# A change to a kernel

A Trainium2 kernel in raw Bass. Each change is traced through the code before it is run; then its result is given, and at the end why.

## The inputs

The reference program's inputs, by name, type and shape:

~~~text
dense_ctx: float32 [512, 16]
ids: int32 [512, 39]
tbl_0: float32 [1000, 16]
tbl_1: float32 [1000, 16]
tbl_2: float32 [1250, 16]
tbl_3: float32 [1000, 16]
tbl_4: float32 [1250, 16]
tbl_5: float32 [12500, 16]
tbl_6: float32 [12500, 16]
tbl_7: float32 [1250, 16]
tbl_8: float32 [125000, 16]
tbl_9: float32 [1000, 16]
tbl_10: float32 [125000, 16]
tbl_11: float32 [12500, 16]
tbl_12: float32 [12500, 16]
tbl_13: float32 [125000, 16]
tbl_14: float32 [1250, 16]
tbl_15: float32 [1000, 16]
tbl_16: float32 [125000, 16]
tbl_17: float32 [1250, 16]
tbl_18: float32 [12500, 16]
tbl_19: float32 [1250, 16]
tbl_20: float32 [125000, 16]
tbl_21: float32 [1000, 16]
tbl_22: float32 [12500, 16]
tbl_23: float32 [125000, 16]
tbl_24: float32 [1000, 16]
tbl_25: float32 [1000, 16]
tbl_26: float32 [12500, 16]
tbl_27: float32 [12500, 16]
tbl_28: float32 [1250, 16]
tbl_29: float32 [12500, 16]
tbl_30: float32 [12500, 16]
tbl_31: float32 [12500, 16]
tbl_32: float32 [125000, 16]
tbl_33: float32 [12500, 16]
tbl_34: float32 [1250, 16]
tbl_35: float32 [125000, 16]
tbl_36: float32 [1000, 16]
tbl_37: float32 [1250, 16]
tbl_38: float32 [12500, 16]
W_top1: float32 [400, 512]
b_top1: float32 [512]
W_top2: float32 [512, 256]
b_top2: float32 [256]
W_top3: float32 [256, 1]
L0_rec_f0: float32 [1521, 128]
L0_rec_f1: float32 [4992, 128]
L0_rec_f2: float32 [4992, 128]
~~~

## The kernel

This version passes the check below.

~~~python
import concourse.bass as bass
from concourse import mybir
from contextlib import ExitStack
B, F0, D, M = 512, 39, 16, 128
CH = 128
NCH = B // CH
TB = 128 // D
TPC = CH // TB
POS = CH * D
FP = F0 + 1
NS = (F0 + 1) // 2
SPT = 3
NK = -(-NS // SPT)
PAIR_ROWS = [F0 * len(range(k, NS, NK)) for k in range(NK)]
FACTOR_START = [-NK * j % F0 for j in range(SPT)]
PER = SPT * F0 + NK - 1
LATE = 7
NG = POS // 512
GT = TPC // NG
GB = CH // NG
GROUPS = [list(range(f, min(f + 4, F0))) for f in range(0, F0, 4)]
NQ = len(GROUPS)
RING = 5
ACT_Q = [0, 2, 3, 5, 6, 8]
DVE_Q = [q for q in range(NQ) if q not in ACT_Q]
NA = len(ACT_Q)
PRODS = 3
GRAM_AFTER = 8
STEPS = [("scale", [1, 0]), ("scale", [4]), ("add", [2, 3]), ("add", [5]), ("scale", [7]),
         ("add", [6]), ("scale", [9]), ("add", [8])]
NSTEPS = len(STEPS)
def step_of(q):
    return next(i for i, (_, used) in enumerate(STEPS) if q in used)
def step_before(i):
    earlier = [n for n in range(i) if STEPS[n][0] == STEPS[i][0]]
    return earlier[-1] + 1 if earlier else 0
EVENTS = [(0, "x0P", NG - 1), (0, "x0T", 0), (0, "layer3", 0), (1, "mlp1", 0), (2, "mlp2", 0),
          (3, "mlp3", 0), (5, "layer1", 0), (6, "x0P", 0), (9, "layer1", 1), (10, "x0P", 1), (13, "layer1", 2),
          (14, "x0P", 2), (15, "rows", 2),
          (15, "layer1", 3)]
VPAIRS = 3
VPAIRS_AFTER, FIRST_VPAIRS_AFTER = {1: 0, 5: 1, 9: 2, 13: 3}, {3: 0, 5: 1, 9: 2, 13: 3}
PPAIRS_AFTER = {3: (0, 3, 6), 4: (0, 6, 7), 6: (1, 3, 5), 7: (1, 5, 7), 10: (2, 3, 5), 11: (2, 5, 7), 14: (3, 3, 7)}
PPAIRS = NK - VPAIRS
GATHERS = [10, 5, 3, 0, 0, 8, 1, 1, 1, 8, 1, 1, 0, 0, 0, 0]
FIRST_GATHERS = [2, 4, 3, 0, 0, 9, 2, 1, 1, 9, 2, 1, 1, 4, 0, 0]
assert sum(GATHERS) == sum(FIRST_GATHERS) == F0
FIRST_EVENTS = [(0, "x0P", NG - 1), (0, "rows", 1), (1, "x0T", 0)] + [e for e in EVENTS if e[0] > 0]
TAIL = ["layer3", "mlp1", "mlp2", "mlp3"]
X0T_USES = D // 4
PROLOGUE = [("x0T", 0)] + [("x0P", g) for g in range(NG - 1)] + [("layer1", g) for g in range(NG)]
def zero(c):
    return isinstance(c, int) and c == 0
PROLOGUE_LAYER1 = D // 4 + NG - 1
def uses_of(what):
    return {"x0T": X0T_USES, "rows": 0}.get(what, 1)
def events(first, last):
    out, n = [], 0
    for tile, what, g in FIRST_EVENTS if first else EVENTS:
        if (first and what in TAIL) or (last and what not in TAIL and (what, g) != ("x0P", NG - 1)):
            continue
        out.append((tile, what, g, n))
        n += uses_of(what)
    return out, n
USES = events(False, False)[1]
USES0 = sum(uses_of(what) for what, _ in PROLOGUE)
BASE = USES0 + events(True, False)[1] - USES
assert USES % 2 == 0 and BASE > 0
def layer1_use(c, g):
    if zero(c):
        return (PROLOGUE_LAYER1 + g, 0)
    n = BASE - USES + next(n for _, what, group, n in events(False, False)[0] if (what, group) == ("layer1", g))
    assert n >= 0
    return (n, c)
def bank_of(use):
    return use[0] % 2
def filled(use):
    return use[1] * USES + (use[0] + 1)
def free_before(use):
    return use[1] * (USES // 2) + use[0] // 2
def taken_out(use):
    return use[1] * (USES // 2) + (use[0] // 2 + 1)
def build(nc, t):
    fp32, fp32r, i32, u32 = mybir.dt.float32, mybir.dt.float32r, mybir.dt.int32, mybir.dt.uint32
    ALU, ACT, AX = mybir.AluOpType, mybir.ActivationFunctionType, mybir.AxisListType
    ctx = ExitStack()
    with ctx:
        def sb(name, shape, dt=fp32):
            return ctx.enter_context(nc.sbuf_tensor(name, shape, dt))
        def sem(name):
            return ctx.enter_context(nc.semaphore(name))
        row_ids = sb("row_ids", [CH, 2, F0], i32)
        rows1 = sb("rows1", [CH, F0, D])
        rows = sb("rows", [CH, PER, D])
        x0per = sb("x0per", [PER, CH, D])
        factor = sb("factor", [SPT * F0, 2, 512])
        pairs = sb("pairs", [SPT * F0, 2, NK, 512])
        x0pos = sb("x0pos", [128, TPC, FP])
        x0diag = sb("x0diag", [128, 2, GT, TB, FP])
        x1h = sb("x1h", [M, POS], fp32r)
        x1l = sb("x1l", [M, POS], fp32r)
        w1 = sb("w1", [SPT * F0, NK, M])
        w2h = sb("w2h", [M, F0, M], fp32r)
        w2l = sb("w2l", [M, F0, M], fp32r)
        w3 = sb("w3", [M, F0, M])
        prod = sb("prod", [128, PRODS, 512])
        scaled = sb("scaled", [128, 2, 512])
        added = sb("added", [128, 2, 512])
        both = sb("both", [128, 512])
        x2 = sb("x2", [128, GT, M])
        gram = sb("gram", [M, FP, CH])
        w2raw = gram[:, 0:F0, :]
        periods = rows[:, 0:SPT * F0, :].rearrange("p (j f) d -> p j f d", f=F0)
        EARLY_F, LATE_F = slice(0, F0 - LATE), slice(F0 - LATE, F0)
        w1t = prod[0:SPT * F0, 0:2, :].rearrange("p a n -> p (a n)")[:, 0:NK * M].rearrange("p (k m) -> p k m", m=M)
        sum1 = sb("sum1", [M, NCH, CH])
        sum2 = sb("sum2", [M, CH])
        s3 = sb("s3", [M, CH])
        denseT = sb("denseT", [D, B])
        wt1 = sb("wt1", [128, 3, 512])
        wt1d = sb("wt1d", [D, 512])
        bt1 = sb("bt1", [128, 4])
        wt2 = sb("wt2", [128, 4, 256])
        bt2 = sb("bt2", [128, 2])
        wt3 = sb("wt3", [128, 2])
        h1 = sb("h1", [128, 4, CH])
        h2 = sb("h2", [128, 2, CH])
        y = sb("y", [1, B])
        ident = sb("ident", [128, 128])
        rowmask = sb("rowmask", [128, TB])
        ybank = [ctx.enter_context(nc.psum_tensor(f"ybank{i}", [128, 512], fp32)) for i in range(RING)]
        aux = [ctx.enter_context(nc.psum_tensor(f"aux{i}", [128, 512], fp32)) for i in range(2)]
        gbank = ctx.enter_context(nc.psum_tensor("gbank", [128, 512], fp32))
        w1_in, w2_in, w3_in, top_in = sem("w1_in"), sem("w2_in"), sem("w3_in"), sem("top_in")
        ids_in = sem("ids_in")
        next_ids_in = sem("next_ids_in")
        early_in, late_in = sem("early_in"), sem("late_in")
        rows_copied = sem("rows_copied")
        const_step = sem("const_step")
        w1_step = sem("w1_step")
        x0per_ready = sem("x0per_ready")
        factor_in = [sem("factor_in0"), sem("factor_in1")]
        shifted_in = [[sem(f"shifted_in{p}_{k}") for k in range(NK)] for p in range(2)]
        ppairs_ready = sem("ppairs_ready")
        vpairs_ready = sem("vpairs_ready")
        x0pos_ready = sem("x0pos_ready")
        diag_ready = sem("diag_ready")
        w2h_ready, w2l_ready = sem("w2h_ready"), sem("w2l_ready")
        x1h_ready = sem("x1h_ready")
        x1_ready = sem("x1_ready")
        y_ready = sem("y_ready")
        prod_ready = sem("prod_ready")
        acc_step = sem("acc_step")
        joined = sem("joined")
        folded = sem("folded")
        vfolded = sem("vfolded")
        x2_ready = sem("x2_ready")
        gram_ready = sem("gram_ready")
        gram_drained = sem("gram_drained")
        aux_full = sem("aux_full")
        aux_drained = [sem("aux_drained0"), sem("aux_drained1")]
        out_done = sem("out_done")
        CONSTS = 6
        block = ctx.enter_context(nc.Block())
        def multiplied(c, g, k):
            if zero(c):
                return vpairs_ready, g * NK + k + 1
            if k < VPAIRS:
                return vpairs_ready, c * (NG * VPAIRS) + (NG * (NK - VPAIRS) + g * VPAIRS + k + 1)
            return ppairs_ready, c * (NG * PPAIRS) + ((g - NG) * PPAIRS + k - VPAIRS + 1)
        def slot_count(c, g, dmas):
            return c * (NG // 2 * 16 * dmas) + (g // 2 + 1) * 16 * dmas
        @block.sync
        def _(sp):
            sp.dma_start(row_ids[:, 0, :], t["ids"][0:CH, :]).then_inc(ids_in, 16)
            sp.dma_start(w1[:], t["w1a"]).then_inc(w1_in, 16)
            sp.dma_start(w1t[:, 1:NK, :], t["w1b"][:, 1:NK, :]).then_inc(w1_in, 16)
            sp.dma_start(w1t[F0:, 0, :], t["w1b"][F0:, 0, :]).then_inc(w1_in, 16)
            sp.dma_start(row_ids[:, 1, :], t["ids"][CH:2 * CH, :]).then_inc(next_ids_in, 16)
            def shift(c, g):
                if g == 0:
                    sp.wait_ge(x0per_ready, c + 1)
                if g >= 2:
                    sp.wait_ge(aux_full, filled(layer1_use(c, g - 2)))
                elif not zero(c):
                    sp.wait_ge(x1_ready, c * NG + (g - 1))
                for j, start in enumerate(FACTOR_START):
                    sp.dma_start(factor[j * F0:(j + 1) * F0, g % 2, :],
                                 x0per[start:start + F0, g * GB:(g + 1) * GB, :].rearrange("p b d -> p (b d)")
                                 ).then_inc(factor_in[g % 2], 16)
                for k in range(1, NK):
                    sp.dma_start(pairs[0:PAIR_ROWS[k], g % 2, k, :],
                                 x0per[k:k + PAIR_ROWS[k], g * GB:(g + 1) * GB, :].rearrange("p b d -> p (b d)")
                                 ).then_inc(shifted_in[g % 2][k], 16)
            def next_ids(c):
                sp.wait_ge(rows_copied, c)
                sp.dma_start(row_ids[:, 1, :], t["ids"][bass.ds(c * CH, CH), :]).then_inc(next_ids_in, 16)
            for g in range(NG):
                shift(0, g)
            with sp.Fori(1, NCH - 1) as c:
                for g in range(NG):
                    if g == 0:
                        next_ids(c + 1)
                    shift(c, g)
            for g in range(NG):
                shift(NCH - 1, g)
            last_use = (BASE + events(False, True)[1] + len(TAIL) - 1, NCH - 1)
            sp.wait_ge(aux_drained[bank_of(last_use)], taken_out(last_use))
            sp.dma_start(t["out"].rearrange("b o -> o b"), y[:]).then_inc(out_done, 16)
            sp.wait_ge(out_done, 16)
        @block.gpsimd
        def _(pool):
            def gather(slot, features):
                for f in features:
                    nc.gpsimd.indirect_dma_start(
                        rows1[:, f, :], None, t["tables"][f],
                        bass.IndirectOffsetOnAxis(ap=row_ids[:, slot, f:f + 1].bitcast(u32), axis=0)
                        ).then_inc(early_in if f < F0 - LATE else late_in, 16)
            def multiply_pairs(c, g, start, stop):
                if start == VPAIRS:
                    pool.wait_ge(factor_in[g % 2], slot_count(c, g, SPT))
                for k in range(start, stop):
                    n = PAIR_ROWS[k]
                    pool.wait_ge(shifted_in[g % 2][k], slot_count(c, g, 1))
                    nc.gpsimd.tensor_tensor(pairs[0:n, g % 2, k, :], pairs[0:n, g % 2, k, :], factor[0:n, g % 2, :],
                                            ALU.mult).then_inc(ppairs_ready, 1)
            def spread_x0(c, g):
                if not zero(c) or g >= 2:
                    pool.wait_ge(gram_ready, c * TPC + ((g - 1) * GT + TPC))
                pool.wait_ge(x0pos_ready, c * NG + (g + 1))
                for i in range(GT):
                    last = nc.gpsimd.tensor_tensor(
                        x0diag[:, g % 2, i, :, :], x0pos[:, g * GT + i, :].unsqueeze(1).broadcast_to([128, TB, FP]),
                        rowmask[:].unsqueeze(2).broadcast_to([128, TB, FP]), ALU.mult)
                last.then_inc(diag_ready, 1)
            def fold(c, tt):
                slot = tt % 2
                done = c * TPC + tt
                pool.wait_ge(acc_step, c * (TPC * NSTEPS) + (tt + 2) * NSTEPS)
                nc.gpsimd.tensor_tensor(both[:], scaled[:, slot, :], added[:, slot, :], ALU.add).then_inc(joined, 1)
                pool.wait_ge(joined, done + 3)
                nc.gpsimd.tensor_tensor(both[:, 0:256], both[:, 0:256], both[:, 256:512], ALU.add).then_inc(folded, 1)
                pool.wait_ge(folded, done + 1)
                pool.wait_ge(gram_ready, done + (TPC - GT + 1))
                nc.gpsimd.tensor_tensor(x2[:, tt % GT, :], both[:, 0:128], both[:, 128:256],
                                        ALU.add).then_inc(x2_ready, 1)
            pool.sem_inc(joined, 2)
            pool.wait_ge(ids_in, 16)
            gather(0, range(F0))
            nc.gpsimd.memset(ident[:], 0.0).then_inc(const_step, 1)
            nc.gpsimd.memset(rowmask[:], 1.0).then_inc(const_step, 1)
            nc.gpsimd.memset(x0pos[:, :, F0:FP], 1.0).then_inc(const_step, 1)
            pool.wait_ge(const_step, 3)
            nc.gpsimd.affine_select(out=ident[:], in_=ident[:], compare_op=ALU.not_equal, fill=1.0, base=0,
                                    pattern=[[-1, 128]], channel_multiplier=1).then_inc(const_step, 1)
            nc.gpsimd.affine_select(out=rowmask[:], in_=rowmask[:], compare_op=ALU.is_ge, fill=0.0, base=0,
                                    pattern=[[-D, TB]], channel_multiplier=1).then_inc(const_step, 1)
            pool.wait_ge(const_step, 5)
            nc.gpsimd.affine_select(out=rowmask[:], in_=rowmask[:], compare_op=ALU.is_ge, fill=0.0, base=D - 1,
                                    pattern=[[D, TB]], channel_multiplier=-1).then_inc(const_step, 1)
            pool.wait_ge(const_step, CONSTS)
            pool.wait_ge(next_ids_in, 16)
            pool.wait_ge(rows_copied, 1)
            gather(1, range(F0))
            spread_x0(0, 0)
            def chunk(c, gathers, last):
                for tt in range(TPC - 1 if last else TPC):
                    g, i = tt // GT, tt % GT
                    if tt == 0 and gathers[tt]:
                        pool.wait_ge(next_ids_in, c * 16 + 32)
                        pool.wait_ge(rows_copied, c + 2)
                    fold(c, tt)
                    if i == 0 and g + 1 < NG:
                        spread_x0(c, g + 1)
                    elif i == 0 and not last:
                        spread_x0(c + 1, 0)
                    if tt in PPAIRS_AFTER and not last:
                        multiply_pairs(c + 1, *PPAIRS_AFTER[tt])
                    if gathers[tt]:
                        gather(1, range(sum(gathers[:tt]), sum(gathers[:tt + 1])))
            chunk(0, FIRST_GATHERS, False)
            with pool.Fori(1, NCH - 2) as c:
                chunk(c, GATHERS, False)
            chunk(NCH - 2, [0] * TPC, False)
            chunk(NCH - 1, [0] * TPC, True)
        @block.tensor
        def _(pe):
            def take_aux(use):
                if not (zero(use[1]) and use[0] < 2):
                    pe.wait_ge(aux_drained[bank_of(use)], free_before(use))
                return aux[bank_of(use)]
            def wait_use(use):
                pe.wait_ge(aux_drained[bank_of(use)], taken_out(use))
            def x0_transposed(c, g, use):
                pe.wait_ge(rows_copied, c + 1)
                for u in range(X0T_USES):
                    bank = take_aux((use[0] + u, use[1]))
                    for j in range(4):
                        last = nc.tensor.transpose(bank[0:PER, j * CH:(j + 1) * CH],
                                                   rows[:, :, 4 * u + j], ident[:])
                    last.then_inc(aux_full, 1)
            def wait_positions(c, use):
                pe.wait_ge(x0per_ready, c + 1)
                pe.wait_ge(aux_drained[bank_of(use)], free_before(use))
            def x0_positions(c, g, use):
                for i in range(GT):
                    tt = g * GT + i
                    last = nc.tensor.transpose(
                        aux[bank_of(use)][:, i * FP:i * FP + F0],
                        x0per[0:F0, tt * TB:(tt + 1) * TB, :].rearrange("p b d -> p (b d)"), ident[0:F0, 0:F0])
                last.then_inc(aux_full, 1)
            def layer1(c, g, use):
                bank = take_aux(use)
                for k, n in enumerate(PAIR_ROWS):
                    pe.wait_ge(*multiplied(c, g, k))
                    last = nc.tensor.matmul(bank[:], w1[0:n, k, :], pairs[0:n, g % 2, k, :],
                                            start=(k == 0), stop=(k == NK - 1))
                last.then_inc(aux_full, 1)
            def gram_product(c, tt):
                g, i = tt // GT, tt % GT
                if i == 0:
                    pe.wait_ge(diag_ready, c * NG + (g + 1))
                pe.wait_ge(x2_ready, c * TPC + (tt + 1))
                pe.wait_ge(gram_drained, c * TPC + (tt + 1))
                nc.tensor.matmul(gbank[:, 0:TB * FP], x2[:, i, :],
                                 x0diag[:, g % 2, i, :, :].rearrange("p r f -> p (r f)"),
                                 start=True, stop=True).then_inc(gram_ready, 1)
            def tile(c, tt):
                if tt % GT == 0:
                    pe.wait_ge(x1_ready, c * NG + (tt // GT + 1))
                for q, feats in enumerate(GROUPS):
                    before, back = (q - RING, 1) if q >= RING else (q - RING + NQ, 0)
                    if before in ACT_Q:
                        pe.wait_ge(prod_ready, c * (TPC * NA) + ((tt + back) * NA + ACT_Q.index(before) + 1))
                    else:
                        pe.wait_ge(acc_step, c * (TPC * NSTEPS) + ((tt + back) * NSTEPS + step_of(before) + 1))
                    n = len(feats) * M
                    out = ybank[q % RING][:, 0:n]
                    pos = slice(tt * 128, (tt + 1) * 128)
                    high = w2h[:, feats[0]:feats[-1] + 1, :].rearrange("p f m -> p (f m)")
                    low = w2l[:, feats[0]:feats[-1] + 1, :].rearrange("p f m -> p (f m)")
                    nc.tensor.matmul(out, x1h[:, pos], high, start=True, stop=False)
                    nc.tensor.matmul(out, x1h[:, pos], low, start=False, stop=False)
                    nc.tensor.matmul(out, x1l[:, pos], high, start=False, stop=True).then_inc(y_ready, 1)
                    if q == GRAM_AFTER and not (zero(c) and tt == 0):
                        gram_product(c, tt - 1)
            def layer3(c, g, use):
                pe.wait_ge(gram_drained, (c + 1) * TPC + 1)
                bank = take_aux(use)
                for f in range(F0):
                    last = nc.tensor.matmul(bank[:, 0:CH], w3[:, f, :], gram[:, f, :],
                                            start=(f == 0), stop=(f == F0 - 1))
                last.then_inc(aux_full, 1)
            def mlp1_start(c, use):
                bank = take_aux(use)
                for i in range(4):
                    cols = slice(i * 128, (i + 1) * 128)
                    nc.tensor.matmul(bank[:, cols], wt1[:, 0, cols],
                                     sum1[:, bass.ds(c, 1), :].rearrange("p c b -> p (c b)"), start=(i == 0), stop=False)
                    nc.tensor.matmul(bank[:, cols], wt1d[:, cols], denseT[:, bass.ds(c * CH, CH)],
                                     start=False, stop=False)
            def mlp1_rest(c, use, before):
                wait_use(before)
                bank = aux[bank_of(use)]
                for i in range(4):
                    cols = slice(i * 128, (i + 1) * 128)
                    nc.tensor.matmul(bank[:, cols], wt1[:, 1, cols], sum2[:], start=False, stop=False)
                    last = nc.tensor.matmul(bank[:, cols], wt1[:, 2, cols], s3[:], start=False, stop=(i == 3))
                last.then_inc(aux_full, 1)
            def mlp1(c, g, use, before):
                mlp1_start(c, use)
                mlp1_rest(c, use, before)
            def mlp2(c, g, use, before):
                wait_use(before)
                bank = take_aux(use)
                for i in range(2):
                    for k in range(4):
                        last = nc.tensor.matmul(bank[:, i * CH:(i + 1) * CH], wt2[:, k, i * 128:(i + 1) * 128],
                                                h1[:, k, :], start=(k == 0), stop=(k == 3))
                last.then_inc(aux_full, 1)
            def mlp3(c, g, use, before):
                wait_use(before)
                bank = take_aux(use)
                for k in range(2):
                    last = nc.tensor.matmul(bank[0:1, 0:CH], wt3[:, k:k + 1], h2[:, k, :],
                                            start=(k == 0), stop=(k == 1))
                last.then_inc(aux_full, 1)
            prep = {"x0T": x0_transposed, "x0P": x0_positions, "layer1": layer1}
            mlp = {"mlp1": mlp1, "mlp2": mlp2, "mlp3": mlp3}
            def keep_busy(matmuls):
                for _ in range(matmuls):
                    nc.tensor.matmul(gbank[:], w1[:, 0, :], w1[:, 0:4, :].rearrange("p k m -> p (k m)"),
                                     start=True, stop=True)
            pe.sem_inc(gram_ready, TPC)
            pe.wait_ge(w1_step, 2)
            pe.wait_ge(early_in, 16 * (F0 - LATE))
            keep_busy(4)
            pe.wait_ge(const_step, CONSTS)
            use = (0, 0)
            for what, g in PROLOGUE:
                if what == "x0P":
                    wait_positions(0, use)
                if (what, g) == ("layer1", 0):
                    keep_busy(3)
                prep[what](0, g, use)
                use = (use[0] + uses_of(what), 0)
            pe.wait_ge(w2h_ready, 1)
            pe.wait_ge(w2l_ready, 1)
            pe.wait_ge(w3_in, 16)
            pe.wait_ge(top_in, 16 * 7)
            def chunk(c, first, last):
                todo, _ = events(first, last)
                base = (USES0, 0) if first else (BASE, c)
                tail_use = None
                for tt in range(TPC):
                    for after, what, g, n in todo:
                        if after == tt and what == "x0P":
                            back = g == NG - 1
                            if not back:
                                wait_positions(c + 1, (base[0] + n - 0, base[1]))
                    tile(c, tt)
                    for after, what, g, n in todo:
                        use = (base[0] + n, base[1])
                        if after != tt or what == "rows":
                            continue
                        if what == "layer3":
                            layer3(c - 1, g, use)
                            tail_use = use
                        elif what in mlp:
                            mlp[what](c - 1, g, use, tail_use)
                            tail_use = use
                        elif what == "x0P" and g == NG - 1:
                            x0_positions(c, g, use)
                        else:
                            prep[what](c + 1, g, use)
            def finish(c):
                use = (BASE + events(False, True)[1], c)
                after = (use[0] + 1, c)
                mlp1_start(c, after)
                pe.wait_ge(gram_drained, c * TPC + TPC)
                keep_busy(1)
                gram_product(c, TPC - 1)
                layer3(c, 0, use)
                mlp1_rest(c, after, use)
                use = after
                for what in TAIL[2:]:
                    before, use = use, (use[0] + 1, c)
                    mlp[what](c, 0, use, before)
            chunk(0, True, False)
            with pe.Fori(1, NCH - 1) as c:
                chunk(c, False, False)
            chunk(NCH - 1, False, True)
            finish(NCH - 1)
        @block.scalar
        def _(act):
            act.dma_start(w2raw, t["f1"].rearrange("(f g) m -> g f m", g=M)).then_inc(w2_in, 16)
            act.dma_start(w3[:], t["f2"].rearrange("(f g) m -> g f m", g=M)).then_inc(w3_in, 16)
            act.dma_start(wt1[:], t["wt1"][0:384, :].rearrange("(k p) n -> p k n", p=128)).then_inc(top_in, 16)
            act.dma_start(wt1d[:], t["wt1"][384:400, :]).then_inc(top_in, 16)
            act.dma_start(wt2[:], t["wt2"].rearrange("(k p) n -> p k n", p=128)).then_inc(top_in, 16)
            act.dma_start(bt1[:], t["bt1"]).then_inc(top_in, 16)
            act.dma_start(bt2[:], t["bt2"]).then_inc(top_in, 16)
            act.dma_start(wt3[:], t["wt3"]).then_inc(top_in, 16)
            act.dma_start(denseT[:], t["denseT"]).then_inc(top_in, 16)
            act.sem_inc(prod_ready, NA)
            act.sem_inc(gram_drained, 1)
            act.wait_ge(w2_in, 16)
            nc.scalar.copy(w2h[:], w2raw).then_inc(w2h_ready, 1)
            def copy_rows(c):
                act.wait_ge(early_in, (c + 1) * (16 * (F0 - LATE)))
                for j in range(SPT):
                    nc.scalar.copy(periods[:, j, EARLY_F, :], rows1[:, EARLY_F, :])
                nc.scalar.copy(rows[:, SPT * F0:PER, :], rows1[:, 0:PER - SPT * F0, :])
                act.wait_ge(late_in, (c + 1) * (16 * LATE))
                nc.scalar.copy(periods[:, :, LATE_F, :], rows1[:, LATE_F, :].unsqueeze(1)
                               .broadcast_to([CH, SPT, LATE, D])).then_inc(rows_copied, 1)
            def x0_transposed(c, g, use):
                if isinstance(c, int) and c == 1:
                    act.wait_ge(*multiplied(0, NG - 1, NK - 1))
                elif not isinstance(c, int):
                    act.wait_ge(*multiplied(c - 1, NG - 1, VPAIRS - 1))
                    act.wait_ge(*multiplied(c - 1, NG - 1, NK - 1))
                for u in range(X0T_USES):
                    now = (use[0] + u, use[1])
                    act.wait_ge(aux_full, filled(now))
                    nc.scalar.copy(x0per[:, :, 4 * u:4 * (u + 1)].rearrange("p b d -> p d b"),
                                   aux[bank_of(now)][0:PER, :].rearrange("p (d b) -> p d b", d=4)
                                   ).then_inc(aux_drained[bank_of(now)], 1)
                for now in ((use[0] + X0T_USES - 2, use[1]), (use[0] + X0T_USES - 1, use[1])):
                    act.wait_ge(aux_drained[bank_of(now)], taken_out(now))
                act.sem_inc(x0per_ready, 1)
            def x0_positions(c, g, use):
                if not zero(c):
                    act.wait_ge(x2_ready, c * TPC + ((g + 1) * GT - TPC))
                    act.wait_ge(diag_ready, c * NG + (g + 1 - NG))
                act.wait_ge(aux_full, filled(use))
                nc.scalar.copy(x0pos[:, g * GT:(g + 1) * GT, 0:F0],
                               aux[bank_of(use)][:, 0:GT * FP].rearrange("p (t f) -> p t f", f=FP)[:, :, 0:F0]
                               ).then_inc(aux_drained[bank_of(use)], 1)
                act.wait_ge(aux_drained[bank_of(use)], taken_out(use))
                act.sem_inc(x0pos_ready, 1)
            def layer1(c, g, use):
                act.wait_ge(aux_full, filled(use))
                nc.scalar.copy(x1h[:, 512 * g:512 * (g + 1)], aux[bank_of(use)][:]).then_inc(x1h_ready, 1)
            def gram_out(c, tt):
                act.wait_ge(gram_ready, c * TPC + tt + (TPC + 1))
                col = (TPC - 1) * TB if isinstance(tt, int) and tt < 0 else tt * TB
                nc.scalar.copy(gram[:, :, bass.ds(col, TB)].rearrange("p f r -> p r f"),
                               gbank[:, 0:TB * FP].rearrange("p (r f) -> p r f", f=FP)).then_inc(gram_drained, 1)
            def tile(c, tt, with_gram):
                for i, q in enumerate(ACT_Q):
                    ahead = NSTEPS if i >= PRODS else 0
                    act.wait_ge(acc_step, c * (TPC * NSTEPS) + tt * NSTEPS + (ahead + step_of(ACT_Q[(i - PRODS) % NA]) + 1))
                    act.wait_ge(y_ready, c * (TPC * NQ) + tt * NQ + (q + 1))
                    for j, f in enumerate(GROUPS[q]):
                        last = nc.scalar.activation(prod[:, i % PRODS, j * M:(j + 1) * M],
                                                    ybank[q % RING][:, j * M:(j + 1) * M], ACT.Copy,
                                                    scale=x0pos[:, bass.ds(tt, 1), f:f + 1].rearrange("p t f -> p (t f)"))
                    last.then_inc(prod_ready, 1)
                    if q == GRAM_AFTER and with_gram:
                        gram_out(c, tt - 1)
            def layer3(c, g, use):
                act.wait_ge(gram_drained, (c + 1) * TPC + 1)
                nc.scalar.copy(sum2[:], gram[:, F0, :])
                act.wait_ge(aux_full, filled(use))
                nc.scalar.copy(s3[:], aux[bank_of(use)][:, 0:CH]).then_inc(aux_drained[bank_of(use)], 1)
            def mlp1(c, g, use):
                act.wait_ge(aux_full, filled(use))
                for i in range(4):
                    last = nc.scalar.activation(h1[:, i, :], aux[bank_of(use)][:, i * CH:(i + 1) * CH], ACT.Relu,
                                                bias=bt1[:, i:i + 1])
                last.then_inc(aux_drained[bank_of(use)], 1)
            def mlp2(c, g, use):
                act.wait_ge(aux_full, filled(use))
                for i in range(2):
                    last = nc.scalar.activation(h2[:, i, :], aux[bank_of(use)][:, i * CH:(i + 1) * CH], ACT.Relu,
                                                bias=bt2[:, i:i + 1])
                last.then_inc(aux_drained[bank_of(use)], 1)
            def mlp3(c, g, use):
                act.wait_ge(aux_full, filled(use))
                nc.scalar.copy(y[:, bass.ds(c * CH, CH)],
                               aux[bank_of(use)][0:1, 0:CH]).then_inc(aux_drained[bank_of(use)], 1)
            prep = {"x0T": x0_transposed, "x0P": x0_positions, "layer1": layer1}
            tail = {"layer3": layer3, "mlp1": mlp1, "mlp2": mlp2, "mlp3": mlp3}
            copy_rows(0)
            use = (0, 0)
            for what, g in PROLOGUE:
                prep[what](0, g, use)
                use = (use[0] + uses_of(what), 0)
            act.wait_ge(top_in, 16 * 7)
            def chunk(c, first, last, copies):
                todo, _ = events(first, last)
                base = (USES0, 0) if first else (BASE, c)
                tt = 0
                while tt < TPC:
                    if tt % GT == 0:
                        act.wait_ge(x0pos_ready, c * NG + (tt // GT + 1))
                    stop = min([after for after, *_ in todo if after >= tt] + [(tt // GT + 1) * GT - 1]) + 1
                    if stop - tt == 1 or tt == 0:
                        tile(c, tt, not (first and tt == 0))
                        stop = tt + 1
                    else:
                        with act.Fori(tt, stop) as i:
                            tile(c, i, True)
                    for after, what, g, n in todo:
                        use = (base[0] + n, base[1])
                        if after != stop - 1:
                            continue
                        if what == "rows":
                            if copies:
                                copy_rows(c + g)
                        elif what in tail:
                            tail[what](c - 1, g, use)
                        else:
                            prep[what](c if (what, g) == ("x0P", NG - 1) else c + 1, g, use)
                    tt = stop
            def finish(c):
                gram_out(c, TPC - 1)
                use = (BASE + events(False, True)[1], c)
                for what in TAIL:
                    tail[what](c, 0, use)
                    use = (use[0] + 1, c)
            chunk(0, True, False, True)
            with act.Fori(1, NCH - 2) as c:
                chunk(c, False, False, True)
            chunk(NCH - 2, False, False, False)
            chunk(NCH - 1, False, True, False)
            finish(NCH - 1)
        @block.vector
        def _(dve):
            dve.sem_inc(acc_step, NSTEPS)
            nc.vector.memset(w1t[0:F0, 0, :], 0.0).then_inc(w1_step, 1)
            dve.wait_ge(w1_step, 1)
            dve.wait_ge(w1_in, 16 * 3)
            nc.vector.tensor_tensor(w1[:], w1[:], w1t[:], ALU.add).then_inc(w1_step, 1)
            dve.wait_ge(w2h_ready, 1)
            nc.vector.tensor_tensor(w2l[:], w2raw, w2h[:].bitcast(fp32), ALU.subtract).then_inc(w2l_ready, 1)
            def multiply_pairs(c, g, tiles):
                for k in range(tiles):
                    n = PAIR_ROWS[k]
                    if k == 0:
                        dve.wait_ge(factor_in[g % 2], slot_count(c, g, SPT))
                        shifted = x0per[0:n, g * GB:(g + 1) * GB, :].rearrange("p b d -> p (b d)")
                    else:
                        dve.wait_ge(shifted_in[g % 2][k], slot_count(c, g, 1))
                        shifted = pairs[0:n, g % 2, k, :]
                    nc.vector.tensor_tensor(pairs[0:n, g % 2, k, :], shifted, factor[0:n, g % 2, :],
                                            ALU.mult).then_inc(vpairs_ready, 1)
            def layer1(c, g, use):
                cols = slice(512 * g, 512 * (g + 1))
                dve.wait_ge(x1h_ready, c * NG + (g + 1))
                bank = aux[bank_of(use)]
                nc.vector.tensor_tensor(x1l[:, cols], bank[:], x1h[:, cols].bitcast(fp32),
                                        ALU.subtract).then_inc(x1_ready, 1)
                nc.vector.tensor_reduce(sum1[:, bass.ds(c, 1), g * GB:(g + 1) * GB].rearrange("p c b -> p (c b)"),
                                        bank[:].rearrange("p (b d) -> p b d", d=D), AX.X,
                                        ALU.add).then_inc(aux_drained[bank_of(use)], 1)
            multiply_pairs(0, 0, NK)
            for g in range(NG):
                if g + 1 < NG:
                    multiply_pairs(0, g + 1, NK)
                layer1(0, g, layer1_use(0, g))
            def tiles(c, g, start, stop):
                with dve.Fori(start // 2, stop // 2) as pair:
                    for slot in range(2):
                        tile(c, g, pair * 2 + slot, slot)
            def tile(c, g, tt, slot):
                done = c * (TPC * NSTEPS) + (tt + 1) * NSTEPS
                groups = c * (TPC * NQ) + tt * NQ
                products = c * (TPC * NA) + (tt + 1) * NA
                dve.wait_ge(x0pos_ready, c * NG + (g + 1))
                def product(q):
                    i = ACT_Q.index(q)
                    dve.wait_ge(prod_ready, products + (i + 1))
                    return prod[:, i % PRODS, :]
                dve.wait_ge(joined, c * TPC + tt + 1)
                for i, (kind, used) in enumerate(STEPS):
                    if step_before(i):
                        dve.wait_ge(acc_step, done + step_before(i))
                    if kind == "scale":
                        q = used[0]
                        start = product(used[1]) if len(used) > 1 else scaled[:, slot, :]
                        dve.wait_ge(y_ready, groups + (q + 1))
                        for j, f in enumerate(GROUPS[q]):
                            cols = slice(j * M, (j + 1) * M)
                            last = nc.vector.scalar_tensor_tensor(
                                out=scaled[:, slot, cols], in0=ybank[q % RING][:, cols],
                                scalar=x0pos[:, bass.ds(tt, 1), f:f + 1].rearrange("p t f -> p (t f)"),
                                in1=start[:, cols], op0=ALU.mult, op1=ALU.add)
                    else:
                        terms = [product(q) for q in used]
                        last = nc.vector.tensor_tensor(
                            added[:, slot, :], terms[0], terms[1] if len(terms) > 1 else added[:, slot, :], ALU.add)
                    last.then_inc(acc_step, 1)
            def chunk(c, first, last):
                after = {tile + 1: g for tile, what, g, _ in events(first, last)[0] if what == "layer1"}
                multiply_after = FIRST_VPAIRS_AFTER if first else VPAIRS_AFTER
                start = 0
                for stop in range(2, TPC + 1, 2):
                    if stop % GT == 0 or stop in after or stop - 1 in multiply_after:
                        tiles(c, start // GT, start, stop)
                        start = stop
                    if stop - 1 in multiply_after and not last:
                        multiply_pairs(c + 1, multiply_after[stop - 1], VPAIRS)
                    if stop in after:
                        layer1(c + 1, after[stop], layer1_use(c + 1, after[stop]))
            def fold_last():
                slot, tiles = (TPC - 1) % 2, NCH * TPC
                dve.wait_ge(acc_step, (tiles + 1) * NSTEPS)
                nc.vector.tensor_tensor(scaled[:, slot, :], scaled[:, slot, :], added[:, slot, :],
                                        ALU.add).then_inc(vfolded, 1)
                dve.wait_ge(vfolded, 1)
                nc.vector.tensor_tensor(scaled[:, slot, 0:256], scaled[:, slot, 0:256], scaled[:, slot, 256:512],
                                        ALU.add).then_inc(vfolded, 1)
                dve.wait_ge(vfolded, 2)
                dve.wait_ge(gram_ready, tiles - GT + TPC)
                dve.wait_ge(x2_ready, tiles - 1)
                nc.vector.tensor_tensor(x2[:, (TPC - 1) % GT, :], scaled[:, slot, 0:128], scaled[:, slot, 128:256],
                                        ALU.add).then_inc(x2_ready, 1)
            chunk(0, True, False)
            with dve.Fori(1, NCH - 1) as c:
                chunk(c, False, False)
            chunk(NCH - 1, False, True)
            fold_last()
def pair_rows():
    pairs = [[((i - NK * j) % F0, (i + k) % F0) for k in range(NK)] for j in range(SPT) for i in range(F0)]
    return [[f * F0 + g for f, g in p] for p in pairs], [[g * F0 + f for f, g in p] for p in pairs]
def kernel(**inputs):
    import numpy as np
    import concourse.bacc as bacc
    from concourse.bass_utils import run_bass_kernel_spmd
    nc = bacc.Bacc("TRN2", target_bir_lowering=False, num_devices=1)
    arrays = {}
    def dram(name, a):
        a = np.ascontiguousarray(a)
        name = f"in_{name}"
        arrays[name] = a
        return nc.dram_tensor(name, a.shape, mybir.dt.from_np(a.dtype), kind="ExternalInput").ap()
    first, second = pair_rows()
    f0 = np.asarray(inputs["L0_rec_f0"])
    t = {
        "ids": dram("ids", inputs["ids"]),
        "tables": [dram(f"table{f}", inputs[f"tbl_{f}"]) for f in range(F0)],
        "w1a": dram("w1a", f0[first]),
        "w1b": dram("w1b", f0[second]),
        "f1": dram("f1", inputs["L0_rec_f1"]),
        "f2": dram("f2", inputs["L0_rec_f2"]),
        "denseT": dram("denseT", np.asarray(inputs["dense_ctx"]).T),
        "wt1": dram("wt1", inputs["W_top1"]),
        "wt2": dram("wt2", inputs["W_top2"]),
        "bt1": dram("bt1", np.asarray(inputs["b_top1"]).reshape(4, 128).T),
        "bt2": dram("bt2", np.asarray(inputs["b_top2"]).reshape(2, 128).T),
        "wt3": dram("wt3", np.asarray(inputs["W_top3"]).reshape(2, 128).T),
        "out": nc.dram_tensor("out", (B, 1), mybir.dt.float32, kind="ExternalOutput").ap(),
    }
    build(nc, t)
    r = run_bass_kernel_spmd(nc, [arrays], core_ids=[0])
    return r.results[0]["out"]
~~~

## The check

Each version is built for the chip and then run in the instruction-level simulator with its race detector on. The run must end, and the outputs must be finite and agree with the reference within bounds. A version can fail by a data race, a semaphore race, a deadlock, NaN or inf, wrong values, a read of memory that it has not written, or a refusal by the build. The simulator fills memory that was never written with NaN and refuses most reads of bytes that still belong to an earlier tile.

## Change 1, to the kernel above

~~~diff
--- before.py
+++ after.py
@@ -36,16 +36,16 @@
     return earlier[-1] + 1 if earlier else 0
 EVENTS = [(0, "x0P", NG - 1), (0, "x0T", 0), (0, "layer3", 0), (1, "mlp1", 0), (2, "mlp2", 0),
           (3, "mlp3", 0), (5, "layer1", 0), (6, "x0P", 0), (9, "layer1", 1), (10, "x0P", 1), (13, "layer1", 2),
-          (14, "x0P", 2), (15, "rows", 2),
-          (15, "layer1", 3)]
+          (14, "x0P", 2), (15, "early rows", 2),
+          (15, "late rows", 2), (15, "layer1", 3)]
 VPAIRS = 3
-VPAIRS_AFTER, FIRST_VPAIRS_AFTER = {1: 0, 5: 1, 9: 2, 13: 3}, {3: 0, 5: 1, 9: 2, 13: 3}
+VPAIRS_AFTER, FIRST_VPAIRS_AFTER = {1: [0], 5: [1], 9: [2], 13: [3]}, {5: [0, 1], 9: [2], 13: [3]}
 PPAIRS_AFTER = {3: (0, 3, 6), 4: (0, 6, 7), 6: (1, 3, 5), 7: (1, 5, 7), 10: (2, 3, 5), 11: (2, 5, 7), 14: (3, 3, 7)}
 PPAIRS = NK - VPAIRS
 GATHERS = [10, 5, 3, 0, 0, 8, 1, 1, 1, 8, 1, 1, 0, 0, 0, 0]
-FIRST_GATHERS = [2, 4, 3, 0, 0, 9, 2, 1, 1, 9, 2, 1, 1, 4, 0, 0]
+FIRST_GATHERS = [0, 5, 4, 0, 0, 9, 2, 1, 1, 9, 2, 1, 1, 4, 0, 0]
 assert sum(GATHERS) == sum(FIRST_GATHERS) == F0
-FIRST_EVENTS = [(0, "x0P", NG - 1), (0, "rows", 1), (1, "x0T", 0)] + [e for e in EVENTS if e[0] > 0]
+FIRST_EVENTS = [(0, "x0P", NG - 1), (0, "early rows", 1), (1, "late rows", 1), (1, "x0T", 0)] + [e for e in EVENTS if e[0] > 0]
 TAIL = ["layer3", "mlp1", "mlp2", "mlp3"]
 X0T_USES = D // 4
 PROLOGUE = [("x0T", 0)] + [("x0P", g) for g in range(NG - 1)] + [("layer1", g) for g in range(NG)]
@@ -53,7 +53,7 @@
     return isinstance(c, int) and c == 0
 PROLOGUE_LAYER1 = D // 4 + NG - 1
 def uses_of(what):
-    return {"x0T": X0T_USES, "rows": 0}.get(what, 1)
+    return {"x0T": X0T_USES, "early rows": 0, "late rows": 0}.get(what, 1)
 def events(first, last):
     out, n = [], 0
     for tile, what, g in FIRST_EVENTS if first else EVENTS:
@@ -266,7 +266,7 @@
             def chunk(c, gathers, last):
                 for tt in range(TPC - 1 if last else TPC):
                     g, i = tt // GT, tt % GT
-                    if tt == 0 and gathers[tt]:
+                    if gathers[tt] and not any(gathers[:tt]):
                         pool.wait_ge(next_ids_in, c * 16 + 32)
                         pool.wait_ge(rows_copied, c + 2)
                     fold(c, tt)
@@ -311,10 +311,12 @@
                 last.then_inc(aux_full, 1)
             def layer1(c, g, use):
                 bank = take_aux(use)
-                for k, n in enumerate(PAIR_ROWS):
+                order = list(range(VPAIRS, NK)) + list(range(VPAIRS)) if (zero(c - 1), g) == (True, 0) else range(NK)
+                for k in order:
+                    n = PAIR_ROWS[k]
                     pe.wait_ge(*multiplied(c, g, k))
                     last = nc.tensor.matmul(bank[:], w1[0:n, k, :], pairs[0:n, g % 2, k, :],
-                                            start=(k == 0), stop=(k == NK - 1))
+                                            start=(k == order[0]), stop=(k == order[-1]))
                 last.then_inc(aux_full, 1)
             def gram_product(c, tt):
                 g, i = tt // GT, tt % GT
@@ -421,7 +423,7 @@
                     tile(c, tt)
                     for after, what, g, n in todo:
                         use = (base[0] + n, base[1])
-                        if after != tt or what == "rows":
+                        if after != tt or what in ("early rows", "late rows"):
                             continue
                         if what == "layer3":
                             layer3(c - 1, g, use)
@@ -466,11 +468,12 @@
             act.sem_inc(gram_drained, 1)
             act.wait_ge(w2_in, 16)
             nc.scalar.copy(w2h[:], w2raw).then_inc(w2h_ready, 1)
-            def copy_rows(c):
+            def early_rows(c):
                 act.wait_ge(early_in, (c + 1) * (16 * (F0 - LATE)))
                 for j in range(SPT):
                     nc.scalar.copy(periods[:, j, EARLY_F, :], rows1[:, EARLY_F, :])
                 nc.scalar.copy(rows[:, SPT * F0:PER, :], rows1[:, 0:PER - SPT * F0, :])
+            def late_rows(c):
                 act.wait_ge(late_in, (c + 1) * (16 * LATE))
                 nc.scalar.copy(periods[:, :, LATE_F, :], rows1[:, LATE_F, :].unsqueeze(1)
                                .broadcast_to([CH, SPT, LATE, D])).then_inc(rows_copied, 1)
@@ -541,8 +544,10 @@
                 nc.scalar.copy(y[:, bass.ds(c * CH, CH)],
                                aux[bank_of(use)][0:1, 0:CH]).then_inc(aux_drained[bank_of(use)], 1)
             prep = {"x0T": x0_transposed, "x0P": x0_positions, "layer1": layer1}
+            copy_rows = {"early rows": early_rows, "late rows": late_rows}
             tail = {"layer3": layer3, "mlp1": mlp1, "mlp2": mlp2, "mlp3": mlp3}
-            copy_rows(0)
+            early_rows(0)
+            late_rows(0)
             use = (0, 0)
             for what, g in PROLOGUE:
                 prep[what](0, g, use)
@@ -566,9 +571,9 @@
                         use = (base[0] + n, base[1])
                         if after != stop - 1:
                             continue
-                        if what == "rows":
+                        if what in copy_rows:
                             if copies:
-                                copy_rows(c + g)
+                                copy_rows[what](c + g)
                         elif what in tail:
                             tail[what](c - 1, g, use)
                         else:
@@ -661,7 +666,8 @@
                         tiles(c, start // GT, start, stop)
                         start = stop
                     if stop - 1 in multiply_after and not last:
-                        multiply_pairs(c + 1, multiply_after[stop - 1], VPAIRS)
+                        for g in multiply_after[stop - 1]:
+                            multiply_pairs(c + 1, g, VPAIRS)
                     if stop in after:
                         layer1(c + 1, after[stop], layer1_use(c + 1, after[stop]))
             def fold_last():
~~~

### Trace

1. The hunks, in order.
- EVENTS: `"rows"` at tile 15 becomes `"early rows"` and `"late rows"`.
- VPAIRS tables become lists. In the first chunk the g=0 multiply moves from after tile 3 to after tile 5 (`pairs`, `vpairs_ready`).
- FIRST_GATHERS changes (`rows1`, `early_in`, `late_in`). FIRST_EVENTS puts early rows at tile 0 and late rows at tile 1.
- `uses_of`: two zero entries.
- Pool `chunk`: the waits on `next_ids_in` and `rows_copied` move to the first tile with a gather.
- PE `layer1`: a k order for c=1, g=0 (`aux` bank, `w1`, `pairs`). PE `chunk`: skips both row names.
- ACT: `copy_rows` is split in two functions and a dict, with both called in the prologue; dispatch goes by name.
- DVE `chunk`: loops over the list.

2. Constants: NS=20, NK=7, PAIR_ROWS = 117 six times then 78, TPC=16, GT=4, NG=4, NCH=4, NSTEPS=8. The new FIRST_GATHERS sums 5+4+9+2+1+1+9+2+1+1+4 = 39, so the assert holds. Both row names count 0 uses, so USES, USES0 and BASE keep their values and the aux bank parity is unchanged. In `events(…, last=True)` both names are filtered, as they are not in TAIL. All users of the old name `"rows"` are replaced: `uses_of`, the PE skip and the ACT dispatch.

3. Do ACT and PE still agree on event order? In the first chunk the ACT list has events at 0 and 1. At tt=0 `stop` is 1; at tt=1 `stop` is 2, so the tile runs singly. After tile 0: x0P(3), early_rows(1). After tile 1: late_rows(1), then x0T(1). PE after tile 1: x0T(1), beginning with `pe.wait_ge(rows_copied, c + 1)`, value 2. ACT's late_rows comes before its own wait on `aux_full`, so there is no inversion. At tile 15 the two row events are adjacent, which gives the old instruction sequence.

4. Can the split let someone see half-copied rows? `rows_copied` is incremented only by the late copy. The Trainium skill's PSUM page calls the ScalarE queue strict FIFO, and the early copies sit ahead of tile 1 and of the late copy there. Previous readers of `rows` are the x0T(0) transposes, whose `aux_full` increments ACT waited for in the prologue. The early_in target is 2·16·32 = 1024 and the late_in target 2·16·7 = 224. Both are reached only by the full second gather, since the third gather needs `rows_copied` at 2. No other increment can meet these waits.

5. Pool's moved waits. First chunk: tt=0 has gathers 0, so nothing is waited for or gathered. At tt=1, `gathers[tt] and not any(gathers[:tt])` is true: waits for next_ids_in ≥ 32 and rows_copied ≥ 2, before fold(0,1). At tt=2, `any` is true, so no second wait. In the loop chunks tt=0 has 10 gathers and waits as before; all-zero lists never wait. So every gather for chunk 2 follows the waits. The ids write by `next_ids(2)` waits for rows_copied 2, which implies the second gather had read slot 1.

6. Does Pool blocked at tt=1 close a cycle? It needs ACT to finish tile 1. ACT tile 1 needs y_ready from PE tile 1, acc_step from DVE tile 1, and `gram_out(0,0)` needing gram_ready 17. PE's gram_product(0,0) needs diag_ready 1 and x2_ready 1, and gram_drained starts at 1. spread_x0(0,0) precedes the chunk and fold(0,0) precedes the wait, so both are supplied. DVE tile 1 needs `joined` ≥ 2, preloaded; tile 2 needs 3, given by fold(0,0); only tile 3 needs fold(0,1). late_rows needs the second gather, issued before the chunk. SP reaches `next_ids(2)` after shift(0,3), which waits on the prologue's layer1(0,1) and nothing in Pool's tile 1. The chain has an end.

7. DVE multiplication. At stop=4, 3 is not in the table; tiles 0–3 run because 4 % GT is 0. At stop=6: tiles 4–5, then multiply_pairs(1,0,3), multiply_pairs(1,1,3), then layer1(1,0). Does g=1 depend on layer1(1,0)? shift(1,1) takes the branch `x1_ready, c * NG + (g - 1)` = 4, done in the prologue, so it does not. Its place after tile 5 is also the old one. vpairs_ready after the prologue is 28; g=0 gives 29–31, g=1 gives 32–34. `multiplied(1,0,k)` asks 12+16+k+1 = 29+k, and (1,1,k) asks 32+k. The counts match.

8. Does anything want g=0 pairs between tiles 3 and 5? PE asks in layer1(1,0) after tile 5. Pool's g=0 part waits on `factor_in` and `shifted_in` only. `x0per`, read by DVE at k=0, is next overwritten in x0T(2), whose wait for `aux_full` follows PE's layer1(1,3), which waited for all seven products. `factor` slot 0 and `pairs` slot 0 are overwritten by shift(1,2), which waits for aux_full of layer1(1,0), whose matmuls waited for all seven products. The later multiply is still covered.

9. The PE order. In the prologue c−1 is −1, so `zero` is False. In chunk(0), c is 1, so order is [3,4,5,6,0,1,2] for g=0. In the loop c is an expression, `isinstance` fails and the order is range(7), whose [0] and [-1] are 0 and 6. `c - 1` on such an expression already occurs in PE's `chunk`, in `layer3(c - 1, g, use)`. Start falls on k=3: its output is `bank[:]`, 128 partitions by 512, so the written bits of the whole bank are cleared and set. Contraction rows 117 or 78 do not alter the output area. Stop falls on k=2, and that matmul carries aux_full. The Trainium skill's TensorE page says MATMULs complete in program order, so it is the last.

10. Are the reordered waits live? ppairs_ready 1–4 come from Pool after folds 3 and 4, needing DVE tiles 3 and 4, all before DVE's new multiplies. Pool's fold(0,5) needs DVE tile 5 only. DVE layer1(1,0) waits x1h_ready from ACT, which waits for PE. PE waits on 29–31, already issued ahead of it on DVE. No cycle appears.

11. Weighing: the sum is regrouped for one bank in fp32, which affects only rounding. The riskiest new access is the split copy into `rows`, with tile 1 between, against PE's transposes and the next gather into `rows1`. It is closed by `then_inc(rows_copied, 1)` on the late copy and by the waits for value 2. The next risk, Pool stalled at tt=1, is closed by fold(0,0) and spread_x0(0,0) preceding it. No fault was found, so the version is expected to pass.

Verdict before the run: it passes the check (chance of passing: 92 in 100).

### Result

The version passed the check.

## Why change 1 passed

A near version deadlocked:

~~~text
DeadlockException: Deadlock detected!
simulate(): machine quiescent with 7 timeline(s) still parked — deadlock:
  Core 0: PE waits for PL, PL waits for SP, SP waits for ACT, ACT waits for PE.
  The program has branches, so an instruction said to be still to come may never run.
  Core 0: PE is stuck at I-1544 (EventSemaphore, just before kernel.py:327): x2_ready (Sem142) is 0 and must be >= 1. PL I-472 (TensorTensor, kernel.py:245) would add 1, but comes 4 instructions after I-466, where PL is stuck; 63 more instructions would add to it.
[cut]
~~~

From that version to this one:

~~~diff
--- before.py
+++ after.py
@@ -44,5 +44,5 @@
 PPAIRS = NK - VPAIRS
 GATHERS = [10, 5, 3, 0, 0, 8, 1, 1, 1, 8, 1, 1, 0, 0, 0, 0]
-FIRST_GATHERS = [2, 4, 3, 0, 0, 9, 2, 1, 1, 9, 2, 1, 1, 4, 0, 0]
+FIRST_GATHERS = [0, 5, 4, 0, 0, 9, 2, 1, 1, 9, 2, 1, 1, 4, 0, 0]
 assert sum(GATHERS) == sum(FIRST_GATHERS) == F0
 FIRST_EVENTS = [(0, "x0P", NG - 1), (0, "early rows", 1), (1, "late rows", 1), (1, "x0T", 0)] + [e for e in EVENTS if e[0] > 0]
@@ -267,5 +267,5 @@
                 for tt in range(TPC - 1 if last else TPC):
                     g, i = tt // GT, tt % GT
-                    if tt == 0 and gathers[tt]:
+                    if gathers[tt] and not any(gathers[:tt]):
                         pool.wait_ge(next_ids_in, c * 16 + 32)
                         pool.wait_ge(rows_copied, c + 2)
~~~

It could most easily have broken at Pool's wait before the chunk-2 gathers. `rows_copied` 2 now comes only from `late_rows(1)`, after ACT's tile 1. That tile's `gram_out(0,0)` waits for `gram_ready` 17, and PE's `gram_product(0,0)` needs `x2_ready` ≥ 1 from `fold(0,0)`.

`FIRST_GATHERS = [0, 5, 4, …]` with `if gathers[tt] and not any(gathers[:tt])` puts the wait at tt=1, after `fold(0,0)`. DVE tile 2, which needs `joined` 3, is also served by then.

In the near version `FIRST_GATHERS` began with 2 and the test was `tt == 0 and gathers[tt]`, so Pool waited before `fold(0,0)`. The message names the ring. PE is held at `x2_ready` 0, which I-472 would raise, 4 instructions after I-466, where Pool is stuck. I-466 is likely the `next_ids_in` ≥ 32 wait, since Pool waits for SP. SP waits for ACT (`rows_copied` 2), and ACT for PE. The original kernel had the same early Pool wait, but its whole row copy came after tile 0, before any need of `x2_ready`.

The rule, from code and message: a wait must not precede, on its queue, an instruction its own producer needs. Each differing line alone, not run: the old list still waits before `fold(0,0)`; the old test with the new list drops the wait.

On a chip. No chip run of this version is shown, and a pass in the simulator leaves that open.

The trace in hindsight. The forecast was right. Steps 5 and 6 decided it: the wait moves to tt=1, and `fold(0,0)` already stands before it, so `x2_ready` 1, `gram_ready` 17 and `joined` 3 can all be met.

Step 10 is false in "Pool's fold(0,5) needs DVE tile 5 only". It also waits for `gram_ready` 5 + 13 = 18, reached by PE's `gram_product(0,1)` in tile 2, so no cycle follows.

The other counts recompute: gathers sum to 39, the targets are 1024 and 224, and `vpairs_ready` runs 29 to 34. The simulator pass settles, for the simulator, the doubts over the reordered matmuls in `layer1` and the split copy. No step rested on left-out lines.

To carry over. When a copy that raises a semaphore moves to a later tile, check on each queue waiting for it, directly or through another engine, that everything the producer's tile needs is issued before that wait.
